# Quartered rounding of the hidden activations, with a re-slotted and partly merged drain after the main pipeline

A Trainium2 kernel in raw Bass, reviewed for correctness before it was run.

## The reference

~~~python
import numpy as np
import jax
import jax.numpy as jnp
def _softmax(x, axis=-1):
    return jax.nn.softmax(x, axis=axis)
def _gelu(x):
    return jax.nn.gelu(x, approximate=True)
def _silu(x):
    return jax.nn.silu(x)
def _sigmoid(x):
    return jax.nn.sigmoid(x)
def _layernorm(x, axis=-1, eps=1e-05):
    m = jnp.mean(x, axis=axis, keepdims=True)
    v = jnp.var(x, axis=axis, keepdims=True)
    return (x - m) / jnp.sqrt(v + eps)
def _scatter_add(tgt, idx, src, axis=0):
    return tgt.at[idx].add(src)
def _segment_sum(src, seg, n):
    return jax.ops.segment_sum(src, seg, n)
kernel_name = 'mk_flamingo_gated_d1_seqx_r4_42acc5'
def setup_inputs(seed: int=0):
    np.random.seed(seed)
    _w = jnp.asarray
    def _rec_inputs():
        import jax
        import jax.numpy as jnp
        _rk = jax.random.key(seed)
        x = 2.818e-05 + 1 * jax.random.normal(jax.random.fold_in(_rk, 1), (4, 512, 512), jnp.float32)
        _lenS = 512 - jax.random.randint(jax.random.fold_in(_rk, 7), (4,), 0, max(1, 512 // 4) + 1, jnp.int32)
        _lenS2 = 512 - jax.random.randint(jax.random.fold_in(_rk, 8), (4,), 0, max(1, 512 // 4) + 1, jnp.int32)
        _ctx_1024P = jax.random.normal(jax.random.fold_in(_rk, 11), (4, 16, 256), jnp.float32)
        _ctx_1024c = jax.random.dirichlet(jax.random.fold_in(_rk, 511), 0.3 * jnp.ones((16,), jnp.float32), (4, 512))
        _ctx_1024t = jnp.einsum('bsk,bkd->bsd', _ctx_1024c, _ctx_1024P)
        _ctx_1024t = _ctx_1024t * jax.lax.rsqrt(jnp.mean(jnp.square(_ctx_1024t)) + 1e-12) * 0.953939
        ctx_1024 = 7.22013e-05 + 1.00017 * (_ctx_1024t + 0.3 * jax.random.normal(jax.random.fold_in(_rk, 611), (4, 512, 256), jnp.float32))
        _g = jax.random.normal(jax.random.fold_in(_rk, 9001), (2, 1), jnp.float32)
        _g = jnp.sign(_g) * jnp.maximum(jnp.abs(_g), 1.0) + (_g == 0) * 1.0
        g_xattn = _g[0]
        g_ffn = _g[1]
        return (x, ctx_1024, g_xattn, g_ffn)
    x, ctx_1024, g_xattn, g_ffn = _rec_inputs()
    def _L0_xattn_setup():
        import jax, jax.numpy as jnp
        import numpy as np
        B_, L_, D_MODEL = (4, 512, 256)
        D_STATE, D_CONV, EXPAND = (16, 4, 2)
        D_INNER = EXPAND * D_MODEL
        DT_RANK = (D_MODEL + 15) // 16
        def silu(x):
            return x * jax.nn.sigmoid(x)
        key = jax.random.key(seed)
        ks = jax.random.split(key, 10)
        f32 = jnp.float32
        hidden_states = jax.random.normal(ks[0], (B_, L_, D_MODEL), dtype=f32)
        z = jax.random.normal(ks[1], (B_, D_INNER, L_), dtype=f32)
        in_proj_w = jax.random.normal(ks[2], (D_INNER, D_MODEL), dtype=f32) * 0.02
        conv_w = jax.random.normal(ks[3], (D_INNER, 1, D_CONV), dtype=f32) * 0.1
        conv_b = jax.random.normal(ks[4], (D_INNER,), dtype=f32) * 0.02
        x_proj_w = jax.random.normal(ks[5], (DT_RANK + 2 * D_STATE, D_INNER), dtype=f32) * 0.02
        dt_proj_w = jax.random.uniform(ks[6], (D_INNER, DT_RANK), dtype=f32, minval=-DT_RANK ** (-0.5), maxval=DT_RANK ** (-0.5))
        dt = jnp.exp(jax.random.uniform(ks[7], (D_INNER,), dtype=f32, minval=np.log(0.001), maxval=np.log(0.1)))
        dt_proj_b = jnp.log(jnp.expm1(dt))
        A_log = jnp.log(jnp.broadcast_to(jnp.arange(1, D_STATE + 1, dtype=f32), (D_INNER, D_STATE)))
        D = jnp.ones((D_INNER,), f32)
        return {'hidden_states': hidden_states, 'z': z, 'in_proj_w': in_proj_w, 'conv_w': conv_w, 'conv_b': conv_b, 'x_proj_w': x_proj_w, 'dt_proj_w': dt_proj_w, 'dt_proj_b': dt_proj_b, 'A_log': A_log, 'D': D}
    _L0_xattn_all = _L0_xattn_setup()
    _L0_xattn_in = {k: v for k, v in _L0_xattn_all.items() if k in ('in_proj_w', 'conv_w', 'conv_b', 'x_proj_w', 'dt_proj_w', 'dt_proj_b', 'A_log', 'D')}
    del _L0_xattn_all
    def _L0_ffn_setup():
        import jax, jax.numpy as jnp
        import numpy as np
        EPS = 1e-05
        RMS_EPS = 1e-06
        def _rmsnorm(x):
            return x * jax.lax.rsqrt(jnp.mean(x * x, axis=-1, keepdims=True) + RMS_EPS)
        def _act_quant(x):
            scale = 127.0 / jnp.clip(jnp.max(jnp.abs(x), axis=-1, keepdims=True), EPS)
            q = jnp.round(jnp.clip(x * scale, -128.0, 127.0)) / scale
            return x + jax.lax.stop_gradient(q - x)
        def _weight_quant(w):
            scale = 1.0 / jnp.clip(jnp.mean(jnp.abs(w)), EPS)
            q = jnp.round(jnp.clip(w * scale, -1.0, 1.0)) / scale
            return w + jax.lax.stop_gradient(q - w)
        def _bitlinear(x, w):
            xq = _act_quant(_rmsnorm(x))
            wq = _weight_quant(w)
            return jnp.einsum('bsi,oi->bso', xq, wq)
        key = jax.random.key(seed)
        k1, k2, k3, k4 = jax.random.split(key, 4)
        B, S, D, F = (2, 512, 512, 2048)
        x = jax.random.normal(k1, (B, S, D), dtype=jnp.float32)
        w_gate = jax.random.normal(k2, (F, D), dtype=jnp.float32) * 0.02
        w_up = jax.random.normal(k3, (F, D), dtype=jnp.float32) * 0.02
        w_down = jax.random.normal(k4, (D, F), dtype=jnp.float32) * 0.02
        return {'x': x, 'w_gate': w_gate, 'w_up': w_up, 'w_down': w_down}
    _L0_ffn_all = _L0_ffn_setup()
    _L0_ffn_in = {k: v for k, v in _L0_ffn_all.items() if k in ('w_gate', 'w_up', 'w_down')}
    del _L0_ffn_all
    return {'x': x, 'ctx_1024': ctx_1024, 'g_xattn': g_xattn, 'g_ffn': g_ffn, 'L0_xattn_in_proj_w': _L0_xattn_in['in_proj_w'], 'L0_xattn_conv_w': _L0_xattn_in['conv_w'], 'L0_xattn_conv_b': _L0_xattn_in['conv_b'], 'L0_xattn_x_proj_w': _L0_xattn_in['x_proj_w'], 'L0_xattn_dt_proj_w': _L0_xattn_in['dt_proj_w'], 'L0_xattn_dt_proj_b': _L0_xattn_in['dt_proj_b'], 'L0_xattn_A_log': _L0_xattn_in['A_log'], 'L0_xattn_D': _L0_xattn_in['D'], 'L0_ffn_w_gate': _L0_ffn_in['w_gate'], 'L0_ffn_w_up': _L0_ffn_in['w_up'], 'L0_ffn_w_down': _L0_ffn_in['w_down']}
def reference(x, ctx_1024, g_xattn, g_ffn, L0_xattn_in_proj_w, L0_xattn_conv_w, L0_xattn_conv_b, L0_xattn_x_proj_w, L0_xattn_dt_proj_w, L0_xattn_dt_proj_b, L0_xattn_A_log, L0_xattn_D, L0_ffn_w_gate, L0_ffn_w_up, L0_ffn_w_down):
    import jax
    import jax.numpy as jnp
    def _L0_xattn_ref(hidden_states, z, in_proj_w, conv_w, conv_b, x_proj_w, dt_proj_w, dt_proj_b, A_log, D):
        import jax, jax.numpy as jnp
        import numpy as np
        B_, L_, D_MODEL = (4, 512, 256)
        D_STATE, D_CONV, EXPAND = (16, 4, 2)
        D_INNER = EXPAND * D_MODEL
        DT_RANK = (D_MODEL + 15) // 16
        def silu(x):
            return x * jax.nn.sigmoid(x)
        Bsz, L, _ = hidden_states.shape
        d_inner, _, d_conv = conv_w.shape
        dt_rank = dt_proj_w.shape[1]
        d_state = A_log.shape[1]
        x = jnp.einsum('bld,ed->bel', hidden_states, in_proj_w)
        xc = jax.lax.conv_general_dilated(x, conv_w, window_strides=(1,), padding=[(d_conv - 1, 0)], feature_group_count=d_inner, dimension_numbers=('NCH', 'OIH', 'NCH'))
        x = silu(xc + conv_b[None, :, None])
        x_dbl = jnp.einsum('bdl,ed->bel', x, x_proj_w)
        dt_low, Bm, Cm = jnp.split(x_dbl, [dt_rank, dt_rank + d_state], axis=1)
        dt = jnp.einsum('brl,dr->bdl', dt_low, dt_proj_w)
        dt = jax.nn.softplus(dt + dt_proj_b[None, :, None])
        A = -jnp.exp(A_log)
        dt_t = jnp.moveaxis(dt, -1, 0)
        B_t = jnp.moveaxis(Bm, -1, 0)
        C_t = jnp.moveaxis(Cm, -1, 0)
        u_t = jnp.moveaxis(x, -1, 0)
        def step(state, inp):
            d, b, c, u = inp
            dA = jnp.exp(d[..., None] * A)
            state = state * dA + (d * u)[..., None] * b[:, None, :]
            y = jnp.einsum('bdn,bn->bd', state, c)
            return (state, y)
        state0 = jnp.zeros((Bsz, d_inner, d_state), x.dtype)
        _, ys = jax.lax.scan(step, state0, (dt_t, B_t, C_t, u_t))
        y = jnp.moveaxis(ys, 0, 2)
        y = y + D[None, :, None] * x
        y = y * silu(z)
        return jnp.swapaxes(y, 1, 2)
    def _L0_ffn_ref(x, w_gate, w_up, w_down):
        import jax, jax.numpy as jnp
        import numpy as np
        EPS = 1e-05
        RMS_EPS = 1e-06
        def _rmsnorm(x):
            return x * jax.lax.rsqrt(jnp.mean(x * x, axis=-1, keepdims=True) + RMS_EPS)
        def _act_quant(x):
            scale = 127.0 / jnp.clip(jnp.max(jnp.abs(x), axis=-1, keepdims=True), EPS)
            q = jnp.round(jnp.clip(x * scale, -128.0, 127.0)) / scale
            return x + jax.lax.stop_gradient(q - x)
        def _weight_quant(w):
            scale = 1.0 / jnp.clip(jnp.mean(jnp.abs(w)), EPS)
            q = jnp.round(jnp.clip(w * scale, -1.0, 1.0)) / scale
            return w + jax.lax.stop_gradient(q - w)
        def _bitlinear(x, w):
            xq = _act_quant(_rmsnorm(x))
            wq = _weight_quant(w)
            return jnp.einsum('bsi,oi->bso', xq, wq)
        gate = jax.nn.silu(_bitlinear(x, w_gate))
        up = _bitlinear(x, w_up)
        return _bitlinear(gate * up, w_down)
    x = x + jnp.tanh(g_xattn[0]) * _L0_xattn_ref(ctx_1024, _layernorm(x, axis=-1), L0_xattn_in_proj_w, L0_xattn_conv_w, L0_xattn_conv_b, L0_xattn_x_proj_w, L0_xattn_dt_proj_w, L0_xattn_dt_proj_b, L0_xattn_A_log, L0_xattn_D)
    x = x + jnp.tanh(g_ffn[0]) * _L0_ffn_ref(_layernorm(x, axis=-1), L0_ffn_w_gate, L0_ffn_w_up, L0_ffn_w_down)
    return x
_drawn_inputs = setup_inputs
def setup_inputs(seed=0):
    import zlib
    import numpy as np
    out = dict(_drawn_inputs(seed))
    spreads = {'L0_xattn_D': (1.0, 0.6)}
    factors = {'L0_xattn_conv_b': 4.047,
     'L0_xattn_x_proj_w': 8.0,
     'L0_xattn_dt_proj_w': 8.0,
     'L0_xattn_dt_proj_b': 8.0,
     'L0_xattn_A_log': 8.0}
    for name, (base, spread) in spreads.items():
        noise = np.random.default_rng([zlib.crc32(name.encode()), seed]).standard_normal(out[name].shape)
        drawn = base * np.exp(spread * noise) if base else spread * noise
        out[name] = jnp.asarray(drawn.astype(out[name].dtype))
    for name, factor in factors.items():
        out[name] = (out[name] * factor).astype(out[name].dtype)
    return out
~~~

## The kernel before

This version passed the check below.

Parts that the change does not touch are left out, as marked.

~~~python
from contextlib import ExitStack
import concourse.bass as bass
from concourse import mybir
F32 = mybir.dt.float32
BF16 = mybir.dt.bfloat16
FP8 = mybir.dt.float8e4
ALU = mybir.AluOpType
ACT = mybir.ActivationFunctionType
AX = mybir.AxisListType.X
P = 128
BATCH, L, D = 4, 512, 512
DC = 256
NS = 16
RANK = 16
TAPS = 4
F = 2048
NT = D // P
UNITS = BATCH * NT
KC = DC // P
NPROJ = RANK + 2 * NS
GW = 256
FC = F // GW
FK = F // P
WCH = 2048
NW = D * F // P // WCH
LN_EPS, RMS_EPS, Q_EPS = 1e-5, 1e-6, 1e-5
MAGIC = 1.5 * 2.0 ** 23
CH = 2
NCH = NS // CH
NDB = 4
NPR = 4
DK = 3
DPARTS = -(-FK // DK)
HR = FK // 4
VE, RR, NMR, M2, REC, XS, SS, MSQ, RH, F1, M3, REC2, FAC, MH = range(14)
CS, CC, OSC = (14, 15), (16, 17), (18, 19)
LEAD = 32
# ... lines 38 to 50 left out
def build(nc, x, ctxT, g_x, g_f, w_in, w_conv, b_conv, w_xp, w_dt, b_dt, a_log, d_skip, w_gate, w_up, w_down,
          b_rows, out):
    with ExitStack() as stack:
        def sb(name, shape, dt=F32):
            return stack.enter_context(nc.sbuf_tensor(name, shape, dt))
        def ps(name, shape, dt=F32):
            return stack.enter_context(nc.psum_tensor(name, shape, dt))
        def sem(name):
            return stack.enter_context(nc.semaphore(name))
# ... lines 60 to 144 left out
        S = {n: sem(n) for n in names}
        prime_by = {
# ... lines 147 to 149 left out
            "act": "s_zn s_szT f_hqT k_xd k_xdT",
            "dve": "k_tap k_u k_mx k_dt s_scan s_mul s_y f_h f_o f_nm f_hs",
        }
        primed = " ".join(prime_by.values()).split()
# ... lines 154 to 156 left out
        def w(eng, name, value):
            if isinstance(value, int) and value <= 0:
                return
            eng.wait_ge(S[name], value + (LEAD if name in primed else 0))
            if not isinstance(value, int) and eng is nc.gpsimd:
                alone(eng)
# ... lines 163 to 165 left out
        def chain(eng, name, base):
            return Chain(eng, S[name], base, LEAD if name in primed else 0)
        def inc(ins, name):
            ins.then_inc(S[name], 1)
        def phase1_done(eng):
            w(eng, "k_dt", UNITS)
            w(eng, "c_bst", 16 * BATCH)
        def ternary(m, c):
            return wq_gu[:, c, :, m, :] if m < 2 else wq_dn[:, NT * c:NT * c + NT, :]
        def as_ternary(m, v):
            return v.rearrange("p (c f) -> p c f", f=GW if m < 2 else D)
        def raw(m, c):
            return stage[m][:, c * WCH:(c + 1) * WCH] if isinstance(c, int) else stage[m][:, bass.ds(c * WCH, WCH)]
        abs_out = wq_dn[:, 0:2 * NT, :].rearrange("p k d -> p (k d)").bitcast(BF16)
        W_STEPS = {
# ... lines 181 to 185 left out
        for s, c in [(0, c) for c in range(NW)]:
            W_STEPS[0].setdefault(6 + 2 * c, []).append(("p2", (1, c)))
            W_STEPS[3].setdefault(3 + 2 * c, []).append(("p2", (2, c)))
        GATE_SLOT = {"pe": {c: 9 + c for c in range(FC)}, "act": {c: 10 + c for c in range(FC - 2)},
                     "dve": {c: 11 + c for c in range(FC - 2)}}
        LATE_GATES = {FC - 2: 0, FC - 1: 0}
        def gate_bank(c):
            return pG[(c + 1) % 2]
        def merged(s, slots, tables):
            steps = {}
            for t in tables:
                for n, fs in t.items():
                    steps.setdefault(n, []).extend(fs)
            if isinstance(s, int):
                for n, fs in W_STEPS.get(s, {}).items():
                    for name, arg in fs:
                        if name in slots:
                            steps.setdefault(n, []).append(lambda f=slots[name], a=arg: f(a))
            return steps
        @block.sync
        def _(sp):
            prime(sp, prime_by["sp"])
            for b in range(BATCH):
                sp.dma_start(ctx_sb[:, :, b, :], ctxT[b].rearrange("(k p) l -> p k l", p=P)).then_inc(S["c_ctx0" if b == 0 else "c_ctx"], 16)
                if b == 0:
                    sp.dma_start(w_in_sb, w_in.rearrange("(k p) e -> p k e", p=P)).then_inc(S["c_small"], 16)
                    sp.dma_start(w_cv[:, :, :], w_conv).then_inc(S["c_small"], 16)
                    sp.dma_start(b_cv[:, :], b_conv).then_inc(S["c_small"], 16)
            sp.dma_start(stage[0].rearrange("p (k f) -> p k f", k=NT), w_gate.rearrange("(k p) f -> p k f", p=P)).then_inc(S["c_g0"], 16)
            one = lambda v: v.rearrange("(a n) -> a n", a=1)
            for dst, src in ((w_xp_sb[:, :, :], w_xp.rearrange("(t p) n -> p t n", p=P)), (w_dt_sb[0:RANK, :], w_dt),
                             (w_dt_sb[RANK:RANK + 1, :], one(b_dt)), (a_raw[:, :, :], a_log), (d_raw[:, :], d_skip),
# ... lines 218 to 224 left out
            def at(t, b):
                return t[b] if isinstance(b, int) else t[bass.ds(b, 1)].rearrange("a l d -> (a l) d")
            def load_unit(r, k):
                s = NT * r + k
# ... lines 229 to 239 left out
            def store(r, k):
                t = NT * r + k
                if isinstance(t, int) and t < 0:
                    return
                while k < 0:
                    r, k = r - 1, k + NT
                w(sp, "f_o", t + 1)
                sp.dma_start(at(out, r)[k * P:(k + 1) * P, :], o_buf[k % 2]).then_inc(S[f"d_out{k % 2}"], 16)
            def span(r):
# ... lines 249 to 256 left out
            load_b(0)
            w(sp, "k_u", UNITS)
            load_unit(0, 0)
            load_unit(0, 1)
# ... lines 261 to 272 left out
            for j in range(2):
                w(sp, f"d_out{j}", 16 * UNITS // 2)
        @block.tensor
        def _(pe):
# ... lines 277 to 291 left out
            def w_total(m):
                w(pe, "k_abs", NW * m + NW)
                bank = (pC[:, 0, :], pG[1][:, :], pG[0][:, :])[m]
                inc(pe.matmul(bank[:, 0:NW], ones[:, :], w_sum[:, NW * m:NW * m + NW], start=True, stop=True), "k_ws")
            w_total(0)
            w(pe, "c_w", 7 * 16)
            with pe.Fori(0, BATCH) as b:
# ... lines 299 to 304 left out
                for k in range(NT):
                    mm = pe.transpose(pT[:, k * NPROJ:(k + 1) * NPROJ], xd[0:NPROJ, k * P:(k + 1) * P], ident[0:NPROJ, 0:NPROJ])
                inc(mm, "k_tr")
                for t in range(NT):
# ... lines 309 to 313 left out
            def c_bcast(s, n):
# ... lines 315 to 317 left out
                for k in range(NT):
                    mm = pe.transpose(pC[:, n % 2, k * P:(k + 1) * P], c_cur[:, k, n:n + 1].to_broadcast([P, P]), ident[:, :])
                inc(mm, "s_cb")
            def y_sum(n, src):
# ... lines 322 to 325 left out
            def z_transpose(s, done):
                w(pe, "s_sz", s + 1)
                w(pe, "f_o", done)
                for i, src in enumerate((zt, zn)):
                    for k in range(NT):
                        mm = pe.matmul(pT[:, k * P:(k + 1) * P], src[:, k * P:(k + 1) * P], ident[:, :], is_transpose=True,
                                       start=(i == 0 and k == 0), stop=(i == 1 and k == NT - 1), skip_group_check=True)
                inc(mm, "s_szp")
            def norm(t, j, bank, at, before):
                def xq_tr():
                    w(pe, "f_xm", t + 1)
# ... lines 337 to 339 left out
                        mm = pe.transpose(bank[:, k * P:(k + 1) * P], xn[:, k * P:(k + 1) * P], ident[:, :])
                    inc(mm, "f_xqp")
                return {at: [xq_tr]}
            def gates(t, j, slots, shared):
                def gate_up(c):
                    if c == 0:
                        w(pe, "f_xqT", t + 1)
                    if shared and c < 2:
                        w(pe, "f_hqT", HR * t - 1 + c)
                    w(pe, "f_h", FC * t + c - 1)
                    alone(pe)
                    for k in range(NT):
                        mm = pe.matmul(gate_bank(c)[:, :], xqT[j][:, k, :], wq_gu[:, k, c, :, :].rearrange("p m f -> p (m f)"),
                                       start=(k == 0), stop=(k == NT - 1))
                    inc(mm, "f_gu")
                return {slot: [lambda c=c: gate_up(c)] for c, slot in slots.items()}
            def round_h(t, j, banks, slots, shared):
                def hq_tr(r):
                    if r == 0:
                        w(pe, "f_hm", t + 1)
                    if r == 1 and shared:
                        w(pe, "f_xqT", t + 2)
                    w(pe, "f_hqT", HR * t + r - len(banks) + 1)
                    for k in range(4):
                        mm = pe.transpose(banks[r % len(banks)][:, k * P:(k + 1) * P], h_of(t)[:, (4 * r + k) * P:(4 * r + k + 1) * P],
                                          ident[:, :])
                    inc(mm, "f_hqp")
                return _at((slots[r], lambda r=r: hq_tr(r)) for r in range(HR))
            def down_out(t, j, before):
                def down(part):
                    if part == 0:
                        w(pe, "f_hqT", HR * t + HR)
                        w(pe, "f_o", t)
                        for name, value in before:
                            w(pe, name, value)
                        alone(pe)
                    for k in range(part * DK, min(part * DK + DK, FK)):
                        mm = pe.matmul(pT[:, :], hqT[j][:, k, :], wq_dn[:, k, :], start=(k == 0), stop=(k == FK - 1))
                    if part == DPARTS - 1:
                        inc(mm, "f_dn")
                return {part: [lambda part=part: down(part)] for part in range(DPARTS)}
            def unit(s, j, t1, t2, t3):
                tables = [{8: [lambda: z_transpose(s, 0 if t3 is None else t3 + 1)]}]
                if t3 is not None:
                    tables.append(down_out(t3, j, [("s_szT", s)]))
                if t1 is not None:
                    tables.append(norm(t1, j, pG[0], 5, [("f_h", FC * t1)]))
                if t2 is not None:
                    tables.append(round_h(t2, 1 - j, (pG[1], pG[0]), (5, 7, 7, 9), True))
                if t1 is not None:
                    tables.append(gates(t1, j, GATE_SLOT["pe"], True))
                steps = merged(s, {"sum": w_total}, tables)
                for n in range(NS + 1):
                    if n < NS:
                        c_bcast(s, n)
                    if n >= 1:
                        if n == 1:
                            w(pe, "s_y", s)
                        w(pe, "s_mul", s * NS + n)
                        y_sum(n - 1, p_st[(n - 1) % NPR])
                    for f in steps.get(n, []):
                        f()
                w(pe, "s_skip", s + 1)
                y_sum(NS, du_skip)
            _units(pe, unit)
            _flush(lambda t, j: norm(t, j, pT[:, :], 8, [("s_szT", UNITS), ("f_o", t - 2)]),
                   lambda t, j: gates(t, j, {c: c for c in range(FC)}, False),
                   lambda t, j: round_h(t, j, [pA[:, 0, :], pA[:, 1, :], pC[:, 0, :], pC[:, 1, :]], (4, 5, 6, 7), False),
                   lambda t, j: down_out(t, j, [("s_szT", UNITS), ("f_xqT", min(t + 3, UNITS))]))
        @block.gpsimd
        def _(gp):
            prime(gp, prime_by["gp"])
            inc(gp.memset(ident[:, :], 0.0), "k_const")
            inc(gp.memset(ones[:, :], 1.0), "k_const")
            inc(gp.memset(neg_half[:, :], -0.5), "k_const")
            w(gp, "k_const", 3)
            inc(gp.affine_select(out=ident[:, :], in_=ident[:, :], compare_op=ALU.not_equal, fill=1.0, base=0,
                                 pattern=[[-1, P]], channel_multiplier=1), "k_const")
            w(gp, "k_const", 4)
            inc(gp.tensor_copy(ident_b[:, :], ident[:, :]), "k_const")
            inc(gp.memset(dtl[0:32, :], 1.0), "k_const")
            with gp.Fori(0, BATCH) as b:
                for t in range(NT):
                    w(gp, "k_tap", 4 * (2 * b + t // 2) + 3 + t % 2)
                    w(gp, "k_acc", 2 * (b * NT + t) + 2)
                    inc(gp.tensor_tensor(xc[t][:, 1:L], xc[t][:, 1:L], xb[t][:, 1:L], ALU.add), "k_conv")
            with gp.Fori(0, BATCH) as b:
                for t in range(NT):
                    i = b * NT + t
                    w(gp, "k_d1", i + 1)
                    inc(gp.tensor_tensor(d_buf[t], _row(dt_all, i), d_buf[t], ALU.subtract), "k_c")
            w(gp, "k_st", 2 * UNITS)
            zc = chain(gp, "k_zs", 0)
            zc.step(gp.tensor_scalar(z_rstd[:, :], z_mv[:, :, 1], LN_EPS, None, ALU.add))
# ... lines 434 to 441 left out
            def z_gate(s):
                w(gp, "s_zt", s + 1)
                inc(gp.tensor_tensor(zt[:, :], zt[:, :], zn[:, :], ALU.mult), "s_sz")
            def x_rstd(t):
                w(gp, "f_bn", 3 * t + 3)
                w(gp, "f_xn", t)
                inc(gp.tensor_tensor(sm[:, RR:RR + 1], sm[:, VE:VE + 1], neg_half[:, 0:1], ALU.pow), "f_rr")
            def h_rstd(t):
                w(gp, "f_mh", 3 * t + 3)
                inc(gp.tensor_tensor(sm[:, RH:RH + 1], sm[:, MSQ:MSQ + 1], neg_half[:, 0:1], ALU.pow), "f_rh")
            def unit(s, j, t1, t2, t3):
                w(gp, "s_dbu", s * NCH - NCH)
                inc(gp.tensor_tensor(du[j], _row(dt_all, s), _row(u2_all, s), ALU.mult), "s_du")
                w(gp, "s_du", s + 1)
                for c in range(NCH):
                    if c % 2 == 0:
                        w(gp, f"d_bbc{c // 2}", (s // NT) * 16 + 16)
                    w(gp, "s_scan", s * NS + CH * (c - NDB) + CH)
                    inc(gp.tensor_tensor(db[c % NDB], du[j].rearrange("p (a l) -> p a l", a=1).to_broadcast([P, CH, L]),
                                         b_bc[:, CH * c:CH * c + CH, :], ALU.mult), "s_dbu")
                    if c == 2 and not (isinstance(s, int) and s == 0):
                        residual(s - 1, 1 - j)
                    if c == 3:
                        if t1 is not None:
                            x_rstd(t1)
                        if t2 is not None:
                            h_rstd(t2)
                        z_gate(s)
            _units(gp, unit)
            residual(UNITS - 1, 1)
            _flush(lambda t, j: {4: [lambda: x_rstd(t)]}, None, lambda t, j: {1: [lambda: h_rstd(t)]}, None)
        @block.scalar
        def _(act):
            prime(act, prime_by["act"])
            def w_abs(m, c, chunk, dst):
                inc(act.activation(dst, chunk, ACT.Abs, accum_out=w_sum[:, NW * m + c:NW * m + c + 1] if isinstance(c, int)
                                   else w_sum[:, bass.ds(c + NW * m, 1)], saturate=False), "k_abs")
            def w_scale(m, chunk):
                inc(act.activation(chunk, chunk, ACT.Copy, scale=w_inv[:, m:m + 1], bias=MAGIC), "k_p1")
            w(act, "c_small", 48)
            def conv_starts(b, q):
                for t in (2 * q, 2 * q + 1):
                    i = b * NT + t
                    w(act, "k_px", i + 1)
                    w(act, "k_u", i - 3)
                    inc(act.activation(xc[t], px[t], ACT.Identity, scale=w_cv[:, t, TAPS - 1:TAPS], bias=b_cv[:, t:t + 1]), "k_acc")
                    inc(act.activation(xb[t][:, 1:L], px[t][:, 0:L - 1], ACT.Copy, scale=w_cv[:, t, TAPS - 2:TAPS - 1]), "k_acc")
            def silu_tanhs(b, q):
                for t in (2 * q, 2 * q + 1):
                    w(act, "k_conv", b * NT + t + 1)
                    inc(act.activation(th[t], xc[t], ACT.Tanh, scale=0.5), "k_th")
            def gate_sum(b):
                w(act, "k_abs", b)
# ... lines 495 to 507 left out
            with act.Fori(0, BATCH) as b:
                w(act, "k_xdp", b + 1)
                w(act, "c_bst", 16 * b)
                inc(act.activation(xd[0:NPROJ, :], pY[0:NPROJ, :], ACT.Copy, scale=0.5), "k_xd")
                inc(act.activation(dtl[0:RANK, :], pY[0:RANK, :], ACT.Copy, scale=0.5), "k_xd")
                w(act, "k_tr", b + 1)
                inc(act.activation(xdT[:, bass.ds(b, 1), :, :].rearrange("p a t n -> p (a t n)"), pT[:, 0:NT * NPROJ],
                                   ACT.Copy, scale=0.5), "k_xdT")
                w(act, "k_st", NT * b + NT)
                for t in range(NT):
# ... lines 518 to 521 left out
                for t in range(NT):
                    i = b * NT + t
                    w(act, "k_av", i + 1)
                    alone(act)
                    inc(act.activation(_row(dt_all, i), _row(dt_all, i), ACT.Exp, scale=-1.0), "k_e")
                for t in range(NT):
                    i = b * NT + t
                    w(act, "k_e", i + 1)
                    w(act, "k_dt", i - 3)
                    alone(act)
                    inc(act.activation(l_buf[t], _row(dt_all, i), ACT.Ln, bias=1.0), "k_ln")
                w(act, "k_abs", NW + b)
                w_abs(1, b, raw(1, b), abs_out)
# ... lines 535 to 542 left out
            def p3(mc):
                w(act, "k_p2", NW * mc[0] + mc[1] + 1)
                inc(act.activation(ternary(*mc), as_ternary(mc[0], raw(*mc)), ACT.Copy, bias=-MAGIC, saturate=False), "k_p3")
            def absolute(mc):
                w(act, "c_g2", 16)
                w(act, "k_abs", NW * mc[0] + mc[1])
                w_abs(mc[0], mc[1], raw(*mc), abs_out)
            def norm(t, j, bank, at):
                def normalise():
                    w(act, "f_nm", t + 1)
                    w(act, "f_xqp", t)
                    inc(act.activation(xn.rearrange("p (a c) -> p a c", a=NT), _tile(x1, t), ACT.Identity, scale=sm[:, RR:RR + 1],
                                       bias=sm[:, NMR:NMR + 1]), "f_xn")
                def scale_x():
                    w(act, "f_xs", 6 * t + 6)
                    inc(act.activation(xn, xn, ACT.Copy, scale=sm[:, XS:XS + 1], bias=MAGIC), "f_xm")
                def copy_xqT():
                    w(act, "f_xqp", t + 1)
                    w(act, "f_gu", FC * (t - 1))
                    inc(act.activation(xqT[j], bank.rearrange("p (k t) -> p k t", t=P), ACT.Copy, bias=-MAGIC), "f_xqT")
                return {at[0]: [normalise], at[1]: [scale_x], at[2]: [copy_xqT]}
            def gates(t, j, slots):
                def gate_tanh(c):
                    w(act, "f_gu", FC * t + c + 1)
                    w(act, "f_h", FC * t + c - 1)
                    inc(act.activation(t_buf[c % 2], gate_bank(c)[:, 0:GW], ACT.Tanh, scale=sm[:, CS[j]:CS[j] + 1]), "f_t")
                return _at((slot, lambda c=c: gate_tanh(c)) for c, slot in slots.items())
            def round_h(t, j, banks, slots):
                h = h_of(t)
                def squares():
                    w(act, "f_h", FC * t + FC)
                    w(act, "f_sq", t)
                    inc(act.activation(sq_out, h, ACT.Square, accum_out=sm[:, SS:SS + 1]), "f_sq")
                def scale_h():
                    w(act, "f_hs", 5 * t + 5)
                    inc(act.activation(h, h, ACT.Copy, scale=sm[:, FAC:FAC + 1], bias=MAGIC), "f_hm")
                def copy_hqT(r):
                    w(act, "f_hqp", HR * t + r + 1)
                    w(act, "f_dn", t - 1)
                    inc(act.activation(hqT[j][:, 4 * r:4 * r + 4, :], banks[r % len(banks)].rearrange("p (k t) -> p k t", t=P),
                                       ACT.Copy, bias=-MAGIC), "f_hqT")
                return _at([(slots[0], squares), (slots[1], scale_h)] + [(slots[2 + r], lambda r=r: copy_hqT(r)) for r in range(HR)])
            def unit(s, j, t1, t2, t3):
                def exponential(n):
                    w(act, "s_scan", s * NS + n - 1)
                    inc(act.activation(pA[:, n % 2, :], _row(dt_all, s), ACT.Exp,
                                       scale=a_neg[:, bass.ds(s, 1), n:n + 1].rearrange("p a n -> p (a n)")), "s_exp")
                def z_norm():
                    w(act, f"d_xz{j}", (s // 2) * 16 + 16)
                    w(act, "s_szp", s)
                    inc(act.activation(zn[:, :], xz[j], ACT.Identity, scale=z_rstd[:, bass.ds(s, 1)],
                                       bias=z_nmr[:, bass.ds(s, 1)]), "s_zn")
                    w(act, "s_zn", s + 1)
                    inc(act.activation(zt[:, :], zn[:, :], ACT.Tanh, scale=0.5), "s_zt")
                def z_copy():
                    w(act, "s_szp", s + 1)
                    w(act, "s_x1", s)
                    inc(act.activation(szT[:, :], pT[:, :], ACT.Copy, scale=tgate[:, 0:1]), "s_szT")
                def skip():
                    w(act, "s_ytr", (NS + 1) * s)
                    inc(act.activation(du_skip, _row(u2_all, s), ACT.Copy, scale=d_half[:, bass.ds(s, 1)]), "s_skip")
                tables = []
                if t2 is not None:
                    tables.append(gates(t2, 1 - j, LATE_GATES))
                tables.append({0: [z_norm], 9: [z_copy], 14: [skip]})
                if t1 is not None:
                    tables.append(norm(t1, j, pG[0], (2, 4, 6)))
                if t2 is not None:
                    tables.append(round_h(t2, 1 - j, (pG[1], pG[0]), (1, 4, 6, 8, 8, 10)))
                if t1 is not None:
                    tables.append(gates(t1, j, GATE_SLOT["act"]))
                steps = merged(s, {"p1": p1, "p3": p3, "abs": absolute}, tables)
                exponential(0)
                w(act, "s_cb", s * NS)
                inc(act.activation(c_cur[:, :, :], xdT[:, bass.ds(s // NT, 1), :, RANK + NS:NPROJ].rearrange("p a t n -> p (a t) n"),
                                   ACT.Copy), "s_ccur")
                for n in range(NS):
                    if n + 1 < NS:
                        exponential(n + 1)
                    for f in steps.get(n, []):
                        f()
            _units(act, unit)
            _flush(lambda t, j: norm(t, j, pT[:, :], (5, 7, 9)), lambda t, j: gates(t, j, {c: c for c in range(FC)}),
                   lambda t, j: round_h(t, j, [pA[:, 0, :], pA[:, 1, :], pC[:, 0, :], pC[:, 1, :]], (0, 2, 4, 5, 6, 7)), None,
                   lambda t, j: gates(t, j, LATE_GATES))
        @block.vector
        def _(dve):
            prime(dve, prime_by["dve"])
            w(dve, "c_small", 48)
            def taps(b, q):
                tc = chain(dve, "k_tap", 4 * (2 * b + q))
                for lag in (2, 3):
                    for t in (2 * q, 2 * q + 1):
                        if lag == 2:
                            w(dve, "k_acc", 2 * (b * NT + t) + 2)
                        else:
                            w(dve, "k_tap", 4 * (2 * b + q) + 1 + t % 2)
                        v = xb[t][:, lag:L]
                        tc.do(dve.scalar_tensor_tensor(out=v, in0=px[t][:, 0:L - lag], scalar=w_cv[:, t, TAPS - 1 - lag:TAPS - lag],
                                                       in1=v, op0=ALU.mult, op1=ALU.add))
            def silus(b, q):
                for t in (2 * q, 2 * q + 1):
# ... lines 645 to 649 left out
            def w_means(m):
                mc = chain(dve, "k_wm", 3 * m)
                w(dve, "k_ws", m + 1)
                bank = (pC[:, 0, :], pG[1][:, :], pG[0][:, :])[m]
                mc.step(dve.tensor_reduce(w_mean[:, m:m + 1], bank[:, 0:NW], AX, ALU.add))
                mc.step(dve.tensor_scalar(w_mean[:, m:m + 1], w_mean[:, m:m + 1], 1.0 / (F * D), Q_EPS, ALU.mult, ALU.max))
# ... lines 656 to 661 left out
            def w_clip(chunk):
                inc(dve.tensor_scalar(chunk, chunk, MAGIC - 1.0, MAGIC + 1.0, ALU.max, ALU.min), "k_p2")
            w_means(0)
            w(dve, "k_a", 2)
# ... lines 666 to 669 left out
            for c in range(NW):
                w(dve, "k_p1", c + 1)
                w_clip(raw(0, c))
                w(dve, "k_p2", c + 1)
                inc(dve.tensor_scalar(ternary(0, c), as_ternary(0, raw(0, c)), -MAGIC, None, ALU.add, saturate=False), "k_p3")
            w(dve, "c_x", 16)
            with dve.Fori(0, BATCH) as b:
# ... lines 677 to 688 left out
                for t in range(NT):
# ... lines 690 to 692 left out
                    inc(dve.tensor_tensor(_row(dt_all, i), l_buf[t], d_buf[t], ALU.add), "k_dt")
            w(dve, "k_st", UNITS)
            for i in range(UNITS):
                inc(dve.bn_aggr(z_mv[:, i, :], st_x[:, i, :]), "k_st")
            phase1_done(dve)
            w(dve, "k_a", 3)
            def p2(mc):
                w(dve, "k_p1", NW * mc[0] + mc[1] + 1)
                w_clip(raw(*mc))
            col = lambda i: sm[:, i:i + 1]
            def norm(t, j, at):
                def stats():
                    bc = chain(dve, "f_bn", 3 * t)
# ... lines 706 to 730 left out
                a, b, c = at
                return {a: [stats], b: [nmr], c: [x_max], c + .02: [x_clip], c + .04: [x_recip], c + .06: [x_scale]}
            def gates(t, j, slots):
                h = h_of(t)
                def gated(c):
                    w(dve, "f_t", FC * t + c + 1)
                    inc(dve.scalar_tensor_tensor(out=t_buf[c % 2], in0=t_buf[c % 2], scalar=1.0, in1=gate_bank(c)[:, 0:GW],
                                                 op0=ALU.add, op1=ALU.mult), "f_a")
                def times_up(c):
                    w(dve, "f_a", FC * t + c + 1)
                    inc(dve.tensor_tensor(h[:, c * GW:(c + 1) * GW], t_buf[c % 2], gate_bank(c)[:, GW:2 * GW], ALU.mult), "f_h")
                return _at([x for c, slot in slots.items() for x in ((slot - .5, lambda c=c: gated(c)), (slot, lambda c=c: times_up(c)))])
            def round_h(t, j, at):
                cc, osc = col(CC[j]), col(OSC[j])
                hc = chain(dve, "f_hs", 5 * t)
                def h_max():
                    w(dve, "f_h", FC * t + FC)
                    inc(dve.tensor_reduce(col(MH), h_of(t), AX, ALU.max, apply_absolute_value=True), "f_mh")
                def mean_sq():
# ... lines 750 to 764 left out
                def h_scale():
                    hc.settle()
                    hc.do(dve.tensor_scalar(col(FAC), col(REC2), 127.0, col(F1), ALU.mult, ALU.mult))
                a, b, c = at
                return {a: [h_max], b: [mean_sq], c + .01: [h_factor], c + .03: [h_clip], c + .05: [h_recip], c + .07: [h_scale]}
            def down_out(t, j):
                def output():
                    w(dve, "f_dn", t + 1)
                    w(dve, f"d_out{j}", (t // 2) * 16)
                    inc(dve.scalar_tensor_tensor(out=o_buf[j].rearrange("p (a c) -> p a c", a=NT),
                                                 in0=pT[:, :].rearrange("p (a c) -> p a c", a=NT), scalar=col(OSC[j]),
                                                 in1=_tile(x1, t), op0=ALU.mult, op1=ALU.add), "f_o")
                return {6: [output]}
            def unit(s, j, t1, t2, t3):
                tables = []
                if t2 is not None:
                    tables.append(gates(t2, 1 - j, LATE_GATES))
                    tables.append(round_h(t2, 1 - j, (1, 2, 3)))
                if t1 is not None:
                    tables.append(norm(t1, j, (0, 1, 3)))
                    tables.append(gates(t1, j, GATE_SLOT["dve"]))
                if t3 is not None:
                    tables.append(down_out(t3, j))
                steps = merged(s, {"mean": w_means, "p2": p2}, tables)
                for n in range(NS + 1):
                    if n < NS:
                        w(dve, "s_exp", s * NS + n + 1)
                        w(dve, "s_dbu", s * NCH + n // CH + 1)
                        w(dve, "s_mul", s * NS + n - 1)
                        inc(dve.tensor_tensor_scan(h_st[n % 2], pA[:, n % 2, :], db[(n // CH) % NDB][:, n % CH, :], 0.0,
                                                   ALU.mult, ALU.add), "s_scan")
                    _run(steps, n - .5, n)
                    if n >= 1:
                        m = n - 1
                        w(dve, "s_scan", s * NS + m + 1)
                        w(dve, "s_cb", s * NS + m + 1)
                        w(dve, "s_ytr", (NS + 1) * s + m - NPR + (0 if m < NPR else 1))
                        inc(dve.tensor_tensor(p_st[m % NPR], h_st[m % 2], pC[:, m % 2, :], ALU.mult), "s_mul")
                    _run(steps, n, n + .5)
                w(dve, "s_ytr", (NS + 1) * (s + 1))
                w(dve, "s_szT", s + 1)
                inc(dve.tensor_tensor(szT[:, :], pY[:, :], szT[:, :], ALU.mult), "s_y")
            _units(dve, unit)
            _flush(lambda t, j: norm(t, j, (3, 4, 6)), lambda t, j: gates(t, j, {c: c + 1 for c in range(FC)}),
                   lambda t, j: round_h(t, j, (0, 1, 2)), down_out, lambda t, j: gates(t, j, LATE_GATES))
def _row(t, s):
    return t[:, bass.ds(s, 1), :].rearrange("p a l -> p (a l)")
def _tile(x1, t):
    return x1[:, bass.ds((t // NT) * NT, NT), bass.ds(t % NT, 1), :].rearrange("p a t c -> p a (t c)")
def _pairs(eng, early, late):
    def body(b, first):
        early(b, 0)
        if not first:
            late(b - 1, 1)
        early(b, 1)
        late(b, 0)
    body(0, True)
    with eng.Fori(1, BATCH) as b:
        body(b, False)
    late(BATCH - 1, 1)
def _units(eng, unit):
    for s in range(NT + 2):
        unit(s, s % 2, s - NT if s >= NT else None, s - NT - 1 if s > NT else None, None)
    with eng.Fori(NT // 2 + 1, UNITS // 2) as p:
        for j in range(2):
            s = 2 * p + j
            unit(s, j, s - NT, s - NT - 1, s - NT - 2)
def _at(pairs):
    table = {}
    for slot, f in pairs:
        table.setdefault(slot, []).append(f)
    return table
def _run(steps, lo, hi):
    for slot in sorted(k for k in steps if lo <= k < hi):
        for f in steps[slot]:
            f()
def _flush(norm, gates, round_h, down_out, late_gates=None):
    def run(parts):
        steps = {}
        for f, t in parts:
            if f is not None and 0 <= t < UNITS:
                for slot, fs in f(t, t % 2).items():
                    steps.setdefault(slot, []).extend(fs)
        _run(steps, -1, NS + 1)
    run([(late_gates, UNITS - NT - 1), (norm, UNITS - NT)])
    for t in range(UNITS - NT, UNITS + 2):
        run([(round_h, t - 1), (gates, t), (down_out, t - 2)] + ([(norm, t + 1)] if t + 1 < UNITS else []))
_OUT = (BATCH, L, D)
def kernel(**inputs):
    import numpy as np
    import concourse.bacc as bacc
    from concourse.bass_utils import run_bass_kernel_spmd
    pre = "L0_xattn_"
    a = {n: np.asarray(v) for n, v in inputs.items()}
    by_partition = lambda v: v.reshape((NT, P) + v.shape[1:]).swapaxes(0, 1)
    arrays = {
        "x": a["x"],
        "ctxT": a["ctx_1024"].transpose(0, 2, 1),
        "g_x": a["g_xattn"],
        "g_f": a["g_ffn"],
        "w_in": a[pre + "in_proj_w"].T,
        "w_conv": by_partition(a[pre + "conv_w"][:, 0, :]),
        "b_conv": by_partition(a[pre + "conv_b"]),
        "w_xp": a[pre + "x_proj_w"].T,
        "w_dt": a[pre + "dt_proj_w"].T,
# ... lines 870 to 876 left out
    arrays = {n: np.ascontiguousarray(v) for n, v in arrays.items()}
    nc = bacc.Bacc("TRN2", target_bir_lowering=False, num_devices=1)
    aps = [nc.dram_tensor(n, v.shape, F32, kind="ExternalInput").ap() for n, v in arrays.items()]
    b_rows = nc.dram_tensor("b_rows", (BATCH, NS, L), F32, kind="Internal").ap()
    out = nc.dram_tensor("out", _OUT, F32, kind="ExternalOutput").ap()
    build(nc, *aps, b_rows, out)
    r = run_bass_kernel_spmd(nc, [arrays], core_ids=[0])
    return r.results[0]["out"]
~~~

## The change

The in-place scale-and-round of the hidden activations is split into four column quarters, each with its own `f_hm` increment. TensorE can then transpose a quarter as soon as it is rounded, instead of waiting for the whole row. In the drain after the last scan unit, slots are moved so that rounding, gates, normalisation and down-projection of neighbouring tiles interleave more tightly. The first two drain rounds are merged through a per-part `shift`, so that rounding tile 11 overlaps normalising tile 12.

~~~diff
--- before.py
+++ after.py
@@ -354,10 +354,9 @@
                     inc(mm, "f_gu")
                 return {slot: [lambda c=c: gate_up(c)] for c, slot in slots.items()}
             def round_h(t, j, banks, slots, shared):
                 def hq_tr(r):
-                    if r == 0:
-                        w(pe, "f_hm", t + 1)
+                    w(pe, "f_hm", HR * t + r + 1)
                     if r == 1 and shared:
                         w(pe, "f_xqT", t + 2)
                     w(pe, "f_hqT", HR * t + r - len(banks) + 1)
                     for k in range(4):
@@ -401,11 +400,11 @@
                         f()
                 w(pe, "s_skip", s + 1)
                 y_sum(NS, du_skip)
             _units(pe, unit)
-            _flush(lambda t, j: norm(t, j, pT[:, :], 8, [("s_szT", UNITS), ("f_o", t - 2)]),
+            _flush(lambda t, j: norm(t, j, pT[:, :], 8.2, [("s_szT", UNITS), ("f_o", t - 2)]),
                    lambda t, j: gates(t, j, {c: c for c in range(FC)}, False),
-                   lambda t, j: round_h(t, j, [pA[:, 0, :], pA[:, 1, :], pC[:, 0, :], pC[:, 1, :]], (4, 5, 6, 7), False),
+                   lambda t, j: round_h(t, j, [pA[:, 0, :], pA[:, 1, :], pC[:, 0, :], pC[:, 1, :]], (5.6, 6.6, 7.6, 8.6), False),
                    lambda t, j: down_out(t, j, [("s_szT", UNITS), ("f_xqT", min(t + 3, UNITS))]))
         @block.gpsimd
         def _(gp):
             prime(gp, prime_by["gp"])
@@ -468,9 +467,9 @@
                             h_rstd(t2)
                         z_gate(s)
             _units(gp, unit)
             residual(UNITS - 1, 1)
-            _flush(lambda t, j: {4: [lambda: x_rstd(t)]}, None, lambda t, j: {1: [lambda: h_rstd(t)]}, None)
+            _flush(lambda t, j: {3: [lambda: x_rstd(t)]}, None, lambda t, j: {3.5: [lambda: h_rstd(t)]}, None)
         @block.scalar
         def _(act):
             prime(act, prime_by["act"])
             def w_abs(m, c, chunk, dst):
@@ -572,17 +571,20 @@
                 def squares():
                     w(act, "f_h", FC * t + FC)
                     w(act, "f_sq", t)
                     inc(act.activation(sq_out, h, ACT.Square, accum_out=sm[:, SS:SS + 1]), "f_sq")
-                def scale_h():
+                def scale_h(r):
                     w(act, "f_hs", 5 * t + 5)
-                    inc(act.activation(h, h, ACT.Copy, scale=sm[:, FAC:FAC + 1], bias=MAGIC), "f_hm")
+                    quarter = h[:, 4 * r * P:(4 * r + 4) * P]
+                    inc(act.activation(quarter, quarter, ACT.Copy, scale=sm[:, FAC:FAC + 1], bias=MAGIC), "f_hm")
                 def copy_hqT(r):
                     w(act, "f_hqp", HR * t + r + 1)
                     w(act, "f_dn", t - 1)
                     inc(act.activation(hqT[j][:, 4 * r:4 * r + 4, :], banks[r % len(banks)].rearrange("p (k t) -> p k t", t=P),
                                        ACT.Copy, bias=-MAGIC), "f_hqT")
-                return _at([(slots[0], squares), (slots[1], scale_h)] + [(slots[2 + r], lambda r=r: copy_hqT(r)) for r in range(HR)])
+                rounds = range(HR)
+                return _at([(slots[0], squares)] + [(slots[1][r], lambda r=r: scale_h(r)) for r in rounds]
+                           + [(slots[2][r], lambda r=r: copy_hqT(r)) for r in rounds])
             def unit(s, j, t1, t2, t3):
                 def exponential(n):
                     w(act, "s_scan", s * NS + n - 1)
                     inc(act.activation(pA[:, n % 2, :], _row(dt_all, s), ACT.Exp,
@@ -607,9 +609,9 @@
                 tables.append({0: [z_norm], 9: [z_copy], 14: [skip]})
                 if t1 is not None:
                     tables.append(norm(t1, j, pG[0], (2, 4, 6)))
                 if t2 is not None:
-                    tables.append(round_h(t2, 1 - j, (pG[1], pG[0]), (1, 4, 6, 8, 8, 10)))
+                    tables.append(round_h(t2, 1 - j, (pG[1], pG[0]), (1, (4, 5, 6, 7), (6, 8, 8, 10))))
                 if t1 is not None:
                     tables.append(gates(t1, j, GATE_SLOT["act"]))
                 steps = merged(s, {"p1": p1, "p3": p3, "abs": absolute}, tables)
                 exponential(0)
@@ -621,10 +623,11 @@
                         exponential(n + 1)
                     for f in steps.get(n, []):
                         f()
             _units(act, unit)
-            _flush(lambda t, j: norm(t, j, pT[:, :], (5, 7, 9)), lambda t, j: gates(t, j, {c: c for c in range(FC)}),
-                   lambda t, j: round_h(t, j, [pA[:, 0, :], pA[:, 1, :], pC[:, 0, :], pC[:, 1, :]], (0, 2, 4, 5, 6, 7)), None,
+            _flush(lambda t, j: norm(t, j, pT[:, :], (5.2, 7.2, 9)), lambda t, j: gates(t, j, {c: c for c in range(FC)}),
+                   lambda t, j: round_h(t, j, [pA[:, 0, :], pA[:, 1, :], pC[:, 0, :], pC[:, 1, :]],
+                                          (1.2, (4.5, 5.5, 6.5, 7.5), (6.6, 7.6, 8.6, 9.6))), None,
                    lambda t, j: gates(t, j, LATE_GATES))
         @block.vector
         def _(dve):
             prime(dve, prime_by["dve"])
@@ -804,10 +807,10 @@
                 w(dve, "s_ytr", (NS + 1) * (s + 1))
                 w(dve, "s_szT", s + 1)
                 inc(dve.tensor_tensor(szT[:, :], pY[:, :], szT[:, :], ALU.mult), "s_y")
             _units(dve, unit)
-            _flush(lambda t, j: norm(t, j, (3, 4, 6)), lambda t, j: gates(t, j, {c: c + 1 for c in range(FC)}),
-                   lambda t, j: round_h(t, j, (0, 1, 2)), down_out, lambda t, j: gates(t, j, LATE_GATES))
+            _flush(lambda t, j: norm(t, j, (2.2, 4.1, 6.2)), lambda t, j: gates(t, j, {c: c + 1 for c in range(FC)}),
+                   lambda t, j: round_h(t, j, (1.2, 3.2, 4.2)), down_out, lambda t, j: gates(t, j, LATE_GATES))
 def _row(t, s):
     return t[:, bass.ds(s, 1), :].rearrange("p a l -> p (a l)")
 def _tile(x1, t):
     return x1[:, bass.ds((t // NT) * NT, NT), bass.ds(t % NT, 1), :].rearrange("p a t c -> p a (t c)")
@@ -840,16 +843,17 @@
             f()
 def _flush(norm, gates, round_h, down_out, late_gates=None):
     def run(parts):
         steps = {}
-        for f, t in parts:
+        for f, t, shift in parts:
             if f is not None and 0 <= t < UNITS:
                 for slot, fs in f(t, t % 2).items():
-                    steps.setdefault(slot, []).extend(fs)
-        _run(steps, -1, NS + 1)
-    run([(late_gates, UNITS - NT - 1), (norm, UNITS - NT)])
-    for t in range(UNITS - NT, UNITS + 2):
-        run([(round_h, t - 1), (gates, t), (down_out, t - 2)] + ([(norm, t + 1)] if t + 1 < UNITS else []))
+                    steps.setdefault(slot + shift, []).extend(fs)
+        _run(steps, -NS, 2 * NS)
+    t = UNITS - NT
+    run([(late_gates, t - 1, -2), (norm, t, -2), (round_h, t - 1, 0), (gates, t, 8), (down_out, t - 2, 8), (norm, t + 1, 8)])
+    for t in range(UNITS - NT + 1, UNITS + 2):
+        run([(round_h, t - 1, 0), (gates, t, 0), (down_out, t - 2, 0)] + ([(norm, t + 1, 0)] if t + 1 < UNITS else []))
 _OUT = (BATCH, L, D)
 def kernel(**inputs):
     import numpy as np
     import concourse.bacc as bacc
~~~

## The check

The check is the build for the chip, then a run in the instruction-level simulator with its race detector on. The run must end, and the outputs must be finite and agree with the reference within bounds. The ways it can end:

A. it passes
B. a data race: two accesses to the same memory (SBUF, PSUM or DRAM) that nothing orders, a PSUM bank conflict among them
C. a semaphore race: a wait that different increments can meet, or an increment or clear that is not ordered with a wait and can change what the wait sees
D. deadlock or hang: instructions wait on each other for ever, whether the build finds the cycle, the simulator stops, or the run times out
E. NaN or inf turns up in an output or on the way
F. wrong values: finite, but they differ from the reference by more than the check allows
G. a read of memory that was never written or still holds another tile's data, or an access out of bounds
H. the build refuses the kernel: no space, an operand or instruction that the hardware rules do not allow, or a check of the builder such as low-precision accumulation
I. the chip stops the program with an error

## The review, before the run

Constants: HR=4, FC=8, NT=4, UNITS=16, DPARTS=6.

**`f_hm` counts.** ACT now increments four times per tile. Quarter r covers `h[:, 4 * r * P:(4 * r + 4) * P]`, exactly the columns that `hq_tr(r)` transposes. PE waits `HR * t + r + 1` in every round, so each quarter has its own wait. All increments come from ACT in program order, and every waited value is positive, so priming is not needed. No other visible line waits on `f_hm`.

**Main unit.**
- ACT runs scales at 4,5,6,7 and copies at 6,8,8,10. PE transposes at 5,7,7,9.
- `hq_tr(2)` at 7 needs scale 2 and copy 0, both in ACT step 6. `_at` lists the scale first, and copy 0 needs only PE step 5.
- `hq_tr(3)` at 9 needs scale 3 (ACT 7) and copy 1 (ACT 8). No cycle.
- `gate_up(0)` and `gate_up(1)` keep their `f_hqT` waits on pG. At PE step 9 `hq_tr(3)` still precedes `gate_up(0)`, so the next tile's writes of h follow the last transpose.

**Merged drain round (t=12).** Effective slots:
- DVE: late gates -2.5/-2, stats(12) 0.2, h_max(11) 1.2, nmr(12) 2.1, mean_sq(11) 3.2. The x and h chains then alternate from 4.2 to 4.27. Gates(12) run 8.5 to 16, output(10) is at 14, and norm(13) is at 10.2, 12.1 and 14.2.
- GpSimd: x_rstd(12) 1, h_rstd(11) 3.5, x_rstd(13) 11.
- ACT: squares 1.2, normalise(12) 3.2, scales 4.5 to 7.5, scale_x(12) 5.2, copies 6.6 to 9.6, copy_xqT(12) 7, tanh 8 to 15, and norm(13) at 13.2, 15.2 and 17.
- PE: hq_tr 5.6 to 8.6, xq_tr(12) 6.2, gates 8 to 15, down(10) 8 to 13, xq_tr(13) 16.2.

Every wait points to an earlier slot on its producer, or to the same slot with the producer free to go, except DVE's late gates at -2.5, which wait for ACT's late tanhs at -2, the first steps of ACT's drain. `_run(steps, -NS, 2 * NS)` covers -2.5 to 17, so nothing is dropped.

**Later rounds (13 to 17).** The critical chain is stats 2.2, x_rstd 3, nmr 4.1, normalise 5.2, x_max 6.2, scale_x 7.2, xq_tr 8.2, copy_xqT 9. The h chain is squares 1.2, mean_sq 3.2, h_rstd 3.5, h_scale 4.27, scale 4.5, hq_tr 5.6, copy 6.6. The two chains do not close a cycle. round_h runs for 11 to 15, gates 12 to 15, down 10 to 15 and norm 12 to 15, each once.

**PSUM.**
- pT: down(10) waits `f_xqT` 13; xq_tr(13) waits `f_o` 11, which is output(10).
- pA/pC: `f_hm` for tile 11 follows `f_hs`, which follows the last scan and multiply on DVE. Later rounds wait 4t+r-3, the same bank's previous copy.
- pG: `gate_up(c)` waits for times_up(c-2).

**Shared columns of `sm`.** In a later round, norm(t+1) and round_h(t-1) have the same parity, so CC[j] is at risk. The visible h steps that can read it end at 4.27. The x_max to x_scale group begins at 6.2 behind `f_xn`, and ACT waited for the complete `f_hs` at 4.5 before normalise at 5.2. In the merged round tiles 12 and 11 have opposite parity, as in the main unit. FAC is safe: copy_hqT(3) proves that all four scales finished, and the next squares and mean_sq come after it.

**h buffers.** The old drain already wrote h(12) before rounding h(11), so neighbouring tiles had separate storage. h(t) and h(t-2) are separated by PE order: gate_up(t,0) follows the last transpose of t-2.

**hqT/xqT.** The waits on `f_dn` t-1 and `f_gu` FC*(t-1) still match the parity reuse.

**Numerics.** Per-element arithmetic and accumulation order are unchanged. No new uninitialised reads.

Least trusted: the merged round, together with the storage behind `sq_out` and `h_of`, whose definitions are not shown. Squares now run after two gate tanhs in the later rounds, so an alias there would show up as a race.

A 88%, B 5%, C 1%, D 3%, E 0.5%, F 1.5%, G 0.5%, H 0.5%, I 0%.

Forecast: A.

## The result

The version passed the check.

## An earlier try

An earlier version of this change deadlocked:

~~~text
DeadlockException: Deadlock detected!
simulate(): machine quiescent with 12 timeline(s) still parked — deadlock:
  core 0 I-2372: parked on SemWait { wait: SyncWait { sync_type: semaphore, id: 180, ant_name: Some("f_hm"), wait_mode: sem_ge_imm, wait_value: Some(45), wait_reg: None }, receive_overhead_ns: 12 }
  core 0 I-277: parked on SemWait { wait: SyncWait { sync_type: semaphore, id: 184, ant_name: Some("f_o"), wait_mode: sem_ge_imm, wait_value: Some(43), wait_reg: None }, receive_overhead_ns: 0 }
  core 0 I-3391: parked on SemWait { wait: SyncWait { sync_type: semaphore, id: 177, ant_name: Some("f_mh"), wait_mode: sem_ge_imm, wait_value: Some(36), wait_reg: None }, receive_overhead_ns: 35 }
  core 0 I-3393: parked on DeviceAcquire { device: Engine { engine: Pool, component: WAIT_STAGE }, role: OTHER, parts: DeviceParts { mask: 65535, mode: 0 } }
  core 0 I-4740: parked on SemWait { wait: SyncWait { sync_type: semaphore, id: 166, ant_name: Some("f_nm"), wait_mode: sem_ge_imm, wait_value: Some(45), wait_reg: None }, receive_overhead_ns: 4 }
[cut]
~~~

From that version to this one:

~~~diff
--- before.py
+++ after.py
@@ -462,19 +462,19 @@
                         residual(s - 1, 1 - j)
                     if c == 3:
                         if t1 is not None:
                             x_rstd(t1)
                         if t2 is not None:
                             h_rstd(t2)
                         z_gate(s)
             _units(gp, unit)
             residual(UNITS - 1, 1)
-            _flush(lambda t, j: {4: [lambda: x_rstd(t)]}, None, lambda t, j: {1: [lambda: h_rstd(t)]}, None)
+            _flush(lambda t, j: {3: [lambda: x_rstd(t)]}, None, lambda t, j: {3.5: [lambda: h_rstd(t)]}, None)
         @block.scalar
         def _(act):
             prime(act, prime_by["act"])
             def w_abs(m, c, chunk, dst):
                 inc(act.activation(dst, chunk, ACT.Abs, accum_out=w_sum[:, NW * m + c:NW * m + c + 1] if isinstance(c, int)
                                    else w_sum[:, bass.ds(c + NW * m, 1)], saturate=False), "k_abs")
             def w_scale(m, chunk):
                 inc(act.activation(chunk, chunk, ACT.Copy, scale=w_inv[:, m:m + 1], bias=MAGIC), "k_p1")
             w(act, "c_small", 48)
~~~

## Which parts matter

Each of these was run through the same check:

- the change without its part at lines 358 to 359 (from `if r == 0:`) of the kernel before: failed with a data race ("RaceCondition: Single-core race (core 0) / READ(area_f) without proper synchronization with prior op WRITE(area_f) which is Activation instruction #312, but this READ is only synchronized with Activation instructions through #311. / Prior Instruction I-4152 : ACT Activation wait:S[f_hs]>=R[Activation_tmp_4149] out=[dt.float32@area_f_set:[[8192, 128], [1, 512]]] in=[dt.float32@area_f_set:[[8192, 128], [1, 512]], 12582912, dt.float32@area_f_set+6684:[[8192, 128], [1, 1]], 0] func=ActivationFunctionType.Copy  update:S[f_hm]++1")
- the change without its part at lines 405 to 472 (from `_flush(lambda t, j: norm(t, j, pT[:, :], 8, [("s_szT", UNITS), ("f_o",`) of the kernel before: deadlocked ("DeadlockException: Deadlock detected! / simulate(): machine quiescent with 12 timeline(s) still parked — deadlock: /   core 0 I-2372: parked on SemWait { wait: SyncWait { sync_type: semaphore, id: 180, ant_name: Some("f_hm"), wait_mode: sem_ge_imm, wait_value: Some(45), wait_reg: None }, receive_overhead_ns: 12 }")

## Why

**GpSimd order in the merged drain round.** This is the decisive place. An earlier try had every other printed edit and kept the old GpSimd slots, `{4: [lambda: x_rstd(t)]}` and `{1: [lambda: h_rstd(t)]}`. It deadlocked.

With the new `shift`, those slots put `h_rstd(11)` at 1 and `x_rstd(12)` at 4 − 2 = 2. DVE has the opposite order: `nmr` of tile 12 at 4.1 − 2 = 2.1, then `mean_sq` of tile 11 at 3.2.

- GpSimd stands at `h_rstd(11)`, which waits for `3 * 11 + 3` = 36 on `f_mh`. The log shows that wait parked at 36.
- The first of tile 11's three `f_mh` increments is in `h_max`. The others must come from the left-out lines, with `mean_sq` the natural place.
- On DVE `mean_sq` lies behind `nmr(12)`. `nmr(12)` needs `f_rr` from `x_rstd(12)`, which lies behind `h_rstd(11)` on GpSimd. That closes the cycle.

Other parked waits agree.

- `f_nm` at 45 is 32 + 13, with the `LEAD` of 32, so it is `normalise` of tile 12.
- `f_hm` at 45 is 4·11 + 0 + 1, the first transpose round of tile 11.
- `f_o` at 43 is 32 + 11, the store of tile 10.

The body of `nmr` is left out and DVE's own parked wait is cut from the log. The `f_rr` link is therefore inferred from names and from the repair.

The repair sets slots 3 and 3.5. `x_rstd(12)` then runs at 1 and `h_rstd(11)` at 3.5, in the same order as DVE. By reading, the old slots agree with DVE's order in the later rounds, where DVE runs `mean_sq` at 3.2 and `nmr` at 4.1 (not run). The shift by −2 puts `nmr` ahead of `mean_sq` on DVE.

**TensorE slots of the drain.** The run without lines 405 to 472 also deadlocked. That part holds both the TensorE and the GpSimd slots, so the run does not separate them.

By reading, the old TensorE slots would deadlock by themselves in the later rounds (not run). At slot 4, TensorE would issue `hq_tr(0)` before `gate_up(4)`, because `round_h` is listed first. ScalarE runs `gate_tanh(4)` at 4, before `scale_h(0)` at 4.5. `hq_tr(0)` would wait for that scale, the scale would sit behind the tanh, and the tanh would wait for `gate_up(4)`. At 5.6 the transpose follows `gate_up(5)`, and the cycle is gone.

**Wait values of `f_hm`.** ScalarE now increments four times per tile, and `w(pe, "f_hm", HR * t + r + 1)` names exactly the quarter that `hq_tr(r)` reads. Without this part the run failed with a race on `area_f`. The read was ordered only through Activation #311, while #312, a 512-column scale that updates `f_hm`, wrote the bytes.

The arithmetic explains it. The old value for tile 1 is 2, while tile 0 alone already brings the count to 4.

Waiting `HR * t + 1` at round 0 only would also be too weak in the drain (not run). There the `f_hqT` wait is `HR * t + r - 3`, which for r = 1, 2 and 3 names a copy of the previous tile, since `HR * t` is reached when the previous tile's last copy is done. It says nothing of this tile's scales.

**Slot range.** The late gates move to −2 and −2.5, and ScalarE's `copy_xqT` of tile 13 moves to 9 + 8 = 17. The old `_run(steps, -1, NS + 1)` would drop them silently. `_run(steps, -NS, 2 * NS)` keeps them (the old range was not run with the merge).

**Shared banks.** `xq_tr(13)` writes pT at 16.2 behind `f_o` of 11, which is `output(10)`. `down(10)` waits for `f_xqT` of 13, the copy of tile 12 out of pT. The passing run with the race detector supports these orders and the left-out storage of `h_of` and `sq_out`.

## On a chip

A simulator pass does not say that the finer split is faster on a chip. The Trainium skill, page "ScalarE: Activation LUTs", gives every ACTIVATE a fixed cost of about 186 ns plus about 93 ns per pointer operand, and rounding h now pays it four times per tile; no chip run or timing is shown.

## The review in hindsight

The forecast of A was right. The step that decided it was the slot table of the merged round, with the shifts applied for each engine. It has "nmr(12) 2.1, mean_sq(11) 3.2" for DVE and "x_rstd(12) 1, h_rstd(11) 3.5" for GpSimd, and that agreement is exactly what the deadlocked earlier try lacked. The count of `f_hm` against `HR * t + r + 1` was another sound step, and the run without that part failed at that wait.

One real weakness is the sentence "Every wait points to an earlier slot on its producer". It closes all the deadlock questions of the merged round at once and does not single out the pairs with little room. The GpSimd and DVE order of tiles 11 and 12, and `hq_tr(0)` against `gate_up(4)` and `gate_tanh(4)` in the later rounds, each deserved a line. "Least trusted" named the merged round, but then turned to possible aliasing of `sq_out` and `h_of`. The runs shown put the main danger of that round in the order of work on in-order engines.

## What to carry to other kernels

When stages of neighbouring tiles are merged or shifted on several in-order engines, write out each engine's order after the shift and compare every pair of engines that feed each other. Two chains taken in opposite orders by two such engines can deadlock even though each chain is sound. When one instruction is split into several that increment the same semaphore, rescale every waited value and give each consumer the count of its own piece. An old value left in place can already be satisfied by earlier tiles, and then it does not order the reads of this tile.
